# A change to a kernel

A Trainium2 kernel in Tile. Each change is traced through the code before it is run; then its result is given, and at the end why.

## The inputs

From the reference program:

~~~python
kernel_name = 'mk_adj_resnorm_d4_adj_512_0ef04c'
~~~

The reference program's inputs, by name, type and shape:

~~~text
x: float32 [128, 64, 512]
adj: float32 [128, 64, 64]
nodemask: bool [128, 64]
L0_gnn_W1: float32 [1024, 512]
L0_gnn_b1: float32 [1024]
L0_gnn_gamma: float32 [1024]
L0_gnn_beta: float32 [1024]
L0_gnn_W2: float32 [512, 1024]
L0_gnn_b2: float32 [512]
L1_gnn_w: float32 [512, 512]
L1_gnn_a: float32 [512]
L2_gnn_W1: float32 [512, 512]
L2_gnn_b1: float32 [512]
L2_gnn_W2: float32 [512, 512]
L2_gnn_b2: float32 [512]
L2_gnn_W3: float32 [512, 512]
L2_gnn_b3: float32 [512]
L3_gnn_W_qkv: float32 [512, 1536]
L3_gnn_W_out: float32 [512, 512]
L3_gnn_b_out: float32 [512]
~~~

## The kernel

This version passes the check below. Lines that stand in the diff are not repeated here, as marked.

~~~python
from contextlib import ExitStack
import concourse.bass as bass
import concourse.tile as tile
from concourse import mybir
# ... lines 5 to 10 stand in the diff
AX = mybir.AxisListType
P = 128
C = 64
D = 512
DH = 1024
# ... lines 16 to 22 stand in the diff
@with_exitstack
def kernel_body(
# ... lines 25 to 30 stand in the diff
    mask_col: bass.AP,
    mask_node: bass.AP,
    W1T: bass.AP,
    b1: bass.AP,
    gamma: bass.AP,
    beta: bass.AP,
    W2T: bass.AP,
    b2: bass.AP,
    w: bass.AP,
    a: bass.AP,
    gW1: bass.AP,
    gb1: bass.AP,
    gW2: bass.AP,
    gb2: bass.AP,
    gW3: bass.AP,
    gb3: bass.AP,
    Wqkv: bass.AP,
    Wout: bass.AP,
    bout: bass.AP,
    out: bass.AP,
):
    nc = tc.nc
    NT = x.shape[0]
    NPAIR = NT // P
# ... lines 55 to 67 stand in the diff
    nc.vector.tensor_add(identc, ident[:, 0:C], ident[:, C:P])
    bones = const.tile([P, 2, C], FP, name="bones")
# ... lines 70 to 191 stand in the diff
            0.0,
# ... lines 193 to 396 stand in the diff
        mx = small.tile([P, 8], FP, name=f"mx_{q}_{p}", tag="mx")
        nc.vector.reduce_max(mx, d, axis=AX.X)
        nc.vector.tensor_sub(d, d, bcast(mx, 8))
        nc.scalar.activation(d, d, AF.Exp)
        sm = small.tile([P, 8], FP, name=f"sum_{q}_{p}", tag="sum")
        nc.vector.reduce_sum(sm, d, axis=AX.X)
        nc.vector.reciprocal(sm, sm)
# ... lines 404 to 508 stand in the diff
    L3_gnn_W_qkv, L3_gnn_W_out, L3_gnn_b_out,
):
    import numpy as np
    import concourse.bacc as bacc
    from concourse.bass_utils import run_bass_kernel_spmd
    N, C_, D_ = np.shape(x)
    n_pair = N // 2
    mask = np.ascontiguousarray(nodemask).view(np.uint8)
# ... lines 517 to 522 stand in the diff
        mask_col=mask.reshape(n_pair, P).T,
        mask_node=mask.T,
        W1T=np.asarray(L0_gnn_W1).T,
        b1=L0_gnn_b1,
        gamma=L0_gnn_gamma,
        beta=L0_gnn_beta,
        W2T=np.asarray(L0_gnn_W2).T,
        b2=L0_gnn_b2,
        w=L1_gnn_w,
        a=L1_gnn_a,
        gW1=L2_gnn_W1,
        gb1=L2_gnn_b1,
        gW2=L2_gnn_W2,
        gb2=L2_gnn_b2,
        gW3=L2_gnn_W3,
        gb3=L2_gnn_b3,
        Wqkv=wqkv.reshape(D, 3 * D),
        Wout=L3_gnn_W_out,
        bout=L3_gnn_b_out,
    )
    nc = bacc.Bacc("TRN2", target_bir_lowering=False, num_devices=1)
    arrays, args = {}, {}
    for name, v in ins.items():
        v = np.ascontiguousarray(v)
        arrays[f"in_{name}_dram"] = v
        args[name] = nc.dram_tensor(
            f"in_{name}_dram", v.shape, mybir.dt.from_np(v.dtype), kind="ExternalInput"
        ).ap()
    args["out"] = nc.dram_tensor("out_0_dram", (N * C, D), FP, kind="ExternalOutput").ap()
    with tile.TileContext(nc) as tc:
        kernel_body(tc, **args)
    r = run_bass_kernel_spmd(nc, [arrays], core_ids=[0])
    return r.results[0]["out_0_dram"].reshape(N, C, D)
~~~

## The check

Each version is built for the chip and then run in the instruction-level simulator with its race detector on. The run must end, and the outputs must be finite and agree with the reference within bounds. A version can fail by a data race, a semaphore race, a deadlock, NaN or inf, wrong values, a read of memory that it has not written, or a refusal by the build. The simulator fills memory that was never written with NaN and refuses most reads of bytes that still belong to an earlier tile. Tile gives a tile its slot at its first write; tiles of one tag take their slots in the order in which the code first writes them, while other ready work may be reordered; a deadlock over slots is found when the kernel is built. The race detector takes semaphore waits and drains, with what follows from them, as order. Queue order serves between TensorE's matmuls and transposes, except in the row-tile case below; on another engine it does not order a compute instruction's write after an earlier compute instruction's read, whatever the distance. It also counts as data races, when nothing orders them, two engines on one PSUM bank and 32-partition quadrant, reads included; two matmuls from different row tiles of one tiling mode into one bank and quadrant; and two Pool instructions in which different Q7 cores both read or both write the same 16 partitions, the cores being counted from each operand's start partition. A wait on an engine's compute instruction covers its earlier compute instructions. Most reads of SBUF or PSUM bytes last written under another tensor's name are refused, padding included.

## Change 1, to the kernel above

~~~diff
--- before.py
+++ after.py
@@ -5,6 +5,7 @@
 from concourse.masks import make_identity
 from concourse._compat import with_exitstack
 FP = mybir.dt.float32
+FR = mybir.dt.float32r
 U8 = mybir.dt.uint8
 AF = mybir.ActivationFunctionType
 ALU = mybir.AluOpType
@@ -16,7 +17,6 @@
 HEADS = 8
 G = 4
 KD = D // P
-KH = DH // P
 EPS = 1e-5
 BIG = 3.4028234663852886e38
 LA = LD = LG = 0.33
@@ -25,6 +25,7 @@
     ctx: ExitStack,
     tc: tile.TileContext,
     x: bass.AP,
+    adj: bass.AP,
     adjT: bass.AP,
     mask_nat: bass.AP,
     mask_grp: bass.AP,
@@ -55,13 +56,24 @@
     NGRP = NPAIR // G
     SCALE = 64 ** -0.5
     const = ctx.enter_context(tc.tile_pool(name="const", bufs=1))
+    bias = ctx.enter_context(tc.tile_pool(name="bias", bufs=1))
+    wts = ctx.enter_context(tc.tile_pool(name="wts", bufs=12))
+    xp = ctx.enter_context(tc.tile_pool(name="xp", bufs=11))
+    k4 = ctx.enter_context(tc.tile_pool(name="k4", bufs=6))
+    k2 = ctx.enter_context(tc.tile_pool(name="k2", bufs=13))
     grp = ctx.enter_context(tc.tile_pool(name="grp", bufs=2))
-    xp = ctx.enter_context(tc.tile_pool(name="xp", bufs=8))
-    work = ctx.enter_context(tc.tile_pool(name="work", bufs=2))
-    small = ctx.enter_context(tc.tile_pool(name="small", bufs=4))
-    ps_mm = ctx.enter_context(tc.tile_pool(name="ps_mm", bufs=2, space=bass.MemoryType.PSUM))
-    ps_gt = ctx.enter_context(tc.tile_pool(name="ps_gt", bufs=2, space=bass.MemoryType.PSUM))
-    ps_pv = ctx.enter_context(tc.tile_pool(name="ps_pv", bufs=2, space=bass.MemoryType.PSUM))
+    small = ctx.enter_context(tc.tile_pool(name="small", bufs=6))
+    dram = ctx.enter_context(tc.tile_pool(name="dram", bufs=1, space=bass.MemoryType.DRAM))
+    psum = ctx.enter_context(tc.tile_pool(name="psum", bufs=8, space=bass.MemoryType.PSUM))
+    def sb2(shape, dt, name):
+        return k2.tile(shape, dt, name=name, tag="k2")
+    def sb4(shape, dt, name):
+        return k4.tile(shape, dt, name=name, tag="k4")
+    def bank(shape, name):
+        return psum.tile(shape, FP, name=name, tag="ps")
+    xd = [
+        [dram.tile([G * P, D], FP, name=f"xd{n}_{q}") for q in range(NGRP)] for n in range(2)
+    ]
     ident = const.tile([P, P], FP, name="ident")
     make_identity(nc, ident)
     identc = const.tile([P, C], FP, name="identc")
@@ -70,122 +82,109 @@
     nc.vector.memset(bones, 0.0)
     nc.vector.memset(bones[0:C, 0, :], 1.0)
     nc.vector.memset(bones[C:P, 1, :], 1.0)
-    ones = const.tile([P, P], FP, name="ones")
-    nc.vector.memset(ones, 1.0)
-    eps_t = const.tile([P, 1], FP, name="eps_t")
-    nc.vector.memset(eps_t, EPS)
-    def load_row(src, n, name, eng):
-        t = const.tile([P, n], FP, name=name)
-        eng.dma_start(out=t, in_=src.partition_broadcast(P))
+    mhalf = const.tile([P, 1], FP, name="mhalf")
+    nc.gpsimd.memset(mhalf, -0.5)
+    def block_diagonal(name):
+        t = const.tile([P, G, 2, C], FP, name=name)
+        nc.gpsimd.memset(t, 0.0)
         return t
-    def load_weight(src, kc, n, name, eng):
-        t = const.tile([P, kc, n], FP, name=name)
-        eng.dma_start(out=t, in_=src.rearrange("(c p) f -> p c f", p=P))
+    abds = [block_diagonal(f"abd{n}") for n in range(3)]
+    ebds = [block_diagonal(f"ebd{n}") for n in range(2)]
+    def load_abd(n, q):
+        t = abds[n % len(abds)]
+        src = adjT[q * 2 * G : (q + 1) * 2 * G].rearrange("(p g) e i -> g e p i", g=2)
+        for g in range(2):
+            nc.sync.dma_start(out=t[g * C : (g + 1) * C, :, g, :], in_=src[g])
         return t
-    def load_group(q):
-        atc = grp.tile([P, G, C], FP, name=f"atc_{q}", tag="atc")
+    def load_compact(src, q, name):
+        t = grp.tile([P, G, C], FP, name=f"{name}_{q}", tag=name)
         nc.sync.dma_start(
-            out=atc,
-            in_=adjT[q * 2 * G : (q + 1) * 2 * G].rearrange("(p g) e i -> (g e) p i", g=2),
+            out=t,
+            in_=src[q * 2 * G : (q + 1) * 2 * G].rearrange("(p g) e i -> (g e) p i", g=2),
         )
+        return t
+    def load_x(src, phase, q):
         xs = []
         for p in range(G):
-            xt = xp.tile([P, D], FP, name=f"x_{q}_{p}", tag="x")
-            t0 = (q * G + p) * P
-            nc.sync.dma_start(out=xt, in_=x[t0 : t0 + P, :])
+            xt = xp.tile([P, D], FP, name=f"x{phase}_{q}_{p}", tag="x")
+            nc.sync.dma_start(out=xt, in_=src[p * P : (p + 1) * P, :])
             xs.append(xt)
-        mj = grp.tile([P, 2 * G, C], U8, name=f"mj_{q}", tag="mj")
-        nc.sync.dma_start(
-            out=mj.rearrange("p g j -> p (g j)"),
-            in_=mask_nat[q].partition_broadcast(P),
-        )
-        mr = grp.tile([P, G, C], U8, name=f"mr_{q}", tag="mr")
-        for g in range(2):
-            nc.sync.dma_start(
-                out=mr[g * C : (g + 1) * C].rearrange("p a i -> p (a i)"),
-                in_=mask_grp[g, q * G * C : (q + 1) * G * C].partition_broadcast(C),
-            )
-        return atc, xs, mj, mr
-    loaded = {0: load_group(0)}
-    w1 = load_weight(W1T, KD, DH, "w1", nc.scalar)
-    b1_bc = load_row(b1, DH, "b1_bc", nc.gpsimd)
-    ga_bc = load_row(gamma, DH, "ga_bc", nc.gpsimd)
-    be_bc = load_row(beta, DH, "be_bc", nc.gpsimd)
-    b2_bc = load_row(b2, D, "b2_bc", nc.gpsimd)
-    w2 = load_weight(W2T, KH, D, "w2", nc.scalar)
-    ww = load_weight(w, KD, D, "ww", nc.gpsimd)
-    gw = [load_weight(t, KD, D, f"gw{n}", nc.scalar) for n, t in enumerate((gW1, gW2, gW3))]
-    gb = [load_row(t, D, f"gb{n}", nc.gpsimd) for n, t in enumerate((gb1, gb2, gb3))]
-    wqkv = load_weight(Wqkv, KD, 3 * D, "wqkv", nc.scalar)
-    wo = load_weight(Wout, KD, D, "wo", nc.gpsimd)
-    bo_bc = load_row(bout, D, "bo_bc", nc.gpsimd)
-    mcol8 = const.tile([P, NPAIR], U8, name="mcol8")
-    nc.gpsimd.dma_start(out=mcol8, in_=mask_col)
-    mcol = const.tile([P, NPAIR], FP, name="mcol")
-    nc.vector.tensor_copy(mcol, mcol8)
-    mi8 = const.tile([P, 2 * NPAIR], U8, name="mi8")
-    for h2 in range(2):
-        nc.gpsimd.dma_start(out=mi8[h2 * C : (h2 + 1) * C], in_=mask_node)
-    mi = const.tile([P, 2 * NPAIR], FP, name="mi")
-    nc.vector.tensor_copy(mi, mi8)
-    wa_bc = const.tile([P, D], FP, name="wa_bc")
-    def make_wa():
-        a_bc = work.tile([P, D], FP, name="a_bc", tag="sm")
-        nc.gpsimd.dma_start(out=a_bc, in_=a.partition_broadcast(P))
-        wa_col = small.tile([P, KD], FP, name="wa_col", tag="wa_col", bufs=1)
-        for c in range(KD):
-            prod = work.tile([P, D], FP, name=f"waprod_{c}", tag="g", bufs=4)
-            nc.vector.tensor_mul(prod, ww[:, c, :], a_bc)
-            nc.vector.reduce_sum(wa_col[:, c : c + 1], prod, axis=AX.X)
-        dg = work.tile([P, KD, P], FP, name="wa_diag", tag="g", bufs=4)
-        for c in range(KD):
-            nc.vector.tensor_scalar_mul(dg[:, c, :], ident, wa_col[:, c : c + 1])
-        wa_ps = ps_gt.tile([P, D], FP, name="wa_ps", tag="gt")
-        nc.tensor.matmul(wa_ps, ones, dg.rearrange("p c d -> p (c d)"), start=True, stop=True)
-        nc.scalar.copy(wa_bc, wa_ps)
-    def layer_norm(t, n, key):
-        k = n // 512
-        st = small.tile([P, k, 6], FP, name=f"st_{key}", tag=f"st{k}")
-        for c in range(k):
-            nc.vector.bn_stats(st[:, c, :], t[:, c * 512 : (c + 1) * 512])
+        return xs
+    def x_rows(q):
+        return x[q * G * P : (q + 1) * G * P, :]
+    def load_row(src, dst):
+        nc.gpsimd.dma_start(out=dst, in_=src.partition_broadcast(P))
+    def prep_weight(src, c0, name, store):
+        hi = wts.tile([P, KD, 512], FR, name=f"{name}_hi", tag="w")
+        lo = wts.tile([P, KD, 512], FR, name=f"{name}_lo", tag="w")
+        store[name] = (hi, lo)
+        sr = src.rearrange("(c p) f -> p c f", p=P)
+        raws = []
+        for h in range(2):
+            raw = sb4([P, 2, 512], FP, f"{name}_raw{h}")
+            nc.scalar.dma_start(out=raw, in_=sr[:, 2 * h : 2 * h + 2, c0 : c0 + 512])
+            raws.append(raw)
+        yield
+        for h in range(2):
+            cs = slice(2 * h, 2 * h + 2)
+            nc.scalar.copy(hi[:, cs, :], raws[h])
+            nc.vector.tensor_sub(lo[:, cs, :], raws[h], hi[:, cs, :].bitcast(FP))
+            yield
+    W = {}
+    def split(ps, shape, key):
+        hi = sb2(shape, FR, f"{key}_hi")
+        lo = sb2(shape, FR, f"{key}_lo")
+        nc.scalar.copy(hi, ps)
+        nc.vector.tensor_sub(lo, ps, hi.bitcast(FP))
+        return hi, lo
+    def rstd(mv, key):
+        rs = small.tile([P, 1], FP, name=f"rs_{key}", tag="rs")
+        nc.gpsimd.tensor_scalar(rs, mv[:, 1:2], EPS, None, ALU.add)
+        nc.gpsimd.tensor_tensor(rs, rs, mhalf, ALU.pow)
+        return rs
+    def layer_norm(t, key):
+        st = small.tile([P, 6], FP, name=f"st_{key}", tag="st")
+        nc.vector.bn_stats(st, t)
         mv = small.tile([P, 2], FP, name=f"mv_{key}", tag="mv")
-        nc.vector.bn_aggr(mv, st.rearrange("p c s -> p (c s)"))
-        rs = small.tile([P, 1], FP, name=f"rs_{key}", tag="rs")
-        nc.scalar.activation(rs, mv[:, 1:2], AF.Sqrt, bias=eps_t)
-        nc.vector.reciprocal(rs, rs)
+        nc.vector.bn_aggr(mv, st)
+        rs = rstd(mv, key)
         nc.vector.tensor_scalar(t, t, mv[:, 0:1], rs, ALU.subtract, ALU.mult)
     def graph_T(src, c0, mat, key):
-        ps = ps_gt.tile([P, 4, P], FP, name=f"gt_{key}", tag="gt")
+        ps = bank([P, 4, P], f"gt_{key}")
         for c in range(4):
             nc.tensor.matmul(
                 ps[:, c, :], src[:, (c0 + c) * P : (c0 + c + 1) * P], mat, start=True, stop=True
             )
-        t = work.tile([P, 4, P], FP, name=f"aT_{key}", tag="aT", bufs=5)
-        nc.scalar.copy(t, ps)
-        return t
-    def project(parts, wt, cols, key):
-        ps = ps_mm.tile([P, 512], FP, name=f"mm_{key}", tag="mm")
-        n = len(parts)
-        for c in range(n):
-            nc.tensor.matmul(ps, parts[c], wt[:, c, cols], start=(c == 0), stop=(c == n - 1))
-        return ps
-    def chunks(t):
-        return [t[:, c, :] for c in range(4)]
+        return split(ps, [P, 4, P], key)
+    def project(ps, parts, wname, first=True, last=True):
+        hi, lo = parts
+        whi, wlo = W[wname]
+        for c in range(4):
+            nc.tensor.matmul(ps, hi[:, c, :], whi[:, c, :], start=first and c == 0, stop=False)
+            nc.tensor.matmul(ps, hi[:, c, :], wlo[:, c, :], start=False, stop=False)
+        for c in range(4):
+            nc.tensor.matmul(ps, lo[:, c, :], whi[:, c, :], start=False, stop=last and c == 3)
     def bcast(t, n):
         return t.unsqueeze(2).to_broadcast([P, n, C])
-    def block_diag(dst, src, n):
-        for p in range(n):
-            nc.vector.tensor_mul(
-                dst[:, p],
-                src[:, p].unsqueeze(1).to_broadcast([P, 2, C]),
-                bones,
-            )
-    def prepare(q):
-        atc, xs, mj, mr = loaded[q]
-        abd = grp.tile([P, G, 2, C], FP, name=f"abd_{q}", tag="abd")
-        block_diag(abd, atc, G)
-        abd_p = [abd[:, p].rearrange("p g i -> p (g i)") for p in range(G)]
-        ht = work.tile([P, G, P], FP, name=f"ht_{q}", tag="ht", bufs=1)
+    def flat(t):
+        return t.rearrange("p g i -> p (g i)")
+    groups = {}
+    ngroup = [0]
+    def prologue0(q):
+        g = groups[0, q] = {}
+        n = ngroup[0]
+        ngroup[0] += 1
+        g["xs"] = load_x(x_rows(q), 0, q)
+        abd = load_abd(n, q)
+        nat = load_compact(adj, q, "nat")
+        wbc = grp.tile([P, G, C], FP, name=f"wbc_{q}", tag="e", bufs=1)
+        for gg in range(2):
+            first = adj[q * 2 * G : (q + 1) * 2 * G, 0, :].rearrange("(p g) e -> g p e", g=2)
+            nc.sync.dma_start(
+                out=wbc[gg * C : (gg + 1) * C], in_=first[gg].partition_broadcast(C)
+            )
+        yield
+        ht = sb2([P, G, P], FP, f"ht_{q}")
         nc.vector.tensor_scalar(
             ht.rearrange("p a t -> p (a t)"),
             abd.rearrange("p a g i -> p (a g i)"),
@@ -193,204 +192,186 @@
             None,
             ALU.not_equal,
         )
-        def guarded_inverse(dst, src, key):
-            gt0 = small.tile([P, G], FP, name=f"gt0_{key}", tag="gt0")
-            nc.vector.tensor_scalar(gt0, src, 0.0, None, ALU.is_gt)
-            safe = small.tile([P, G], FP, name=f"safe_{key}", tag="safe")
-            nc.vector.tensor_mul(safe, src, gt0)
-            nc.vector.tensor_sub(safe, safe, gt0)
-            nc.vector.tensor_scalar_add(safe, safe, 1.0)
-            nc.vector.reciprocal(safe, safe)
-            nc.vector.tensor_mul(dst, safe, gt0)
-        be = small.tile([P, G], FP, name=f"be_{q}", tag="be")
-        nc.vector.reduce_sum(be, ht, axis=AX.X)
-        beinv = small.tile([P, G], FP, name=f"beinv_{q}", tag="beinv")
-        guarded_inverse(beinv, be, f"be_{q}")
-        hb = work.tile([P, G, P], FP, name=f"hb_{q}", tag="pt")
+        sums = small.tile([P, 2, G], FP, name=f"sums_{q}", tag="sums")
+        nc.vector.reduce_sum(sums[:, 0, :], ht, axis=AX.X)
+        nc.vector.scalar_tensor_tensor(nat, nat, 0.0, wbc, ALU.not_equal, ALU.mult)
+        nc.vector.reduce_sum(sums[:, 1, :], nat, axis=AX.X)
+        gt0 = small.tile([P, 2, G], FP, name=f"gt0_{q}", tag="gt0")
+        nc.vector.tensor_scalar(gt0, sums, 0.0, None, ALU.is_gt)
+        inv = small.tile([P, 2, G], FP, name=f"inv_{q}", tag="inv")
+        nc.vector.tensor_mul(inv, sums, gt0)
+        nc.vector.tensor_sub(inv, inv, gt0)
+        nc.vector.tensor_scalar_add(inv, inv, 1.0)
+        nc.vector.reciprocal(inv, inv)
+        nc.vector.tensor_mul(inv, inv, gt0)
+        g["dinv"] = inv[:, 1, :]
+        yield
+        hb = sb2([P, G, P], FP, f"hb_{q}")
+        nc.vector.tensor_mul(hb, ht, inv[:, 0, :].unsqueeze(2).to_broadcast([P, G, P]))
+        ps = bank([P, G, P], f"sps_{q}")
         for p in range(G):
-            nc.vector.tensor_scalar_mul(hb[:, p, :], ht[:, p, :], beinv[:, p : p + 1])
-        s_ps = ps_gt.tile([P, G, P], FP, name=f"sps_{q}", tag="gt")
-        for p in range(G):
-            nc.tensor.matmul(s_ps[:, p, :], ht[:, p, :], hb[:, p, :], start=True, stop=True)
-        sm = grp.tile([P, G, P], FP, name=f"smat_{q}", tag="smat", bufs=1)
-        nc.scalar.copy(sm, s_ps)
-        wcol = small.tile([P, G], FP, name=f"wcol_{q}", tag="wcol")
-        nc.vector.tensor_add(wcol, abd[:, :, 0, 0], abd[:, :, 1, 0])
-        d_ps = ps_gt.tile([P, 2 * G], FP, name=f"dps_{q}", tag="gt")
-        for p in range(G):
-            nc.tensor.matmul(d_ps[:, p : p + 1], ht[:, p, :], wcol[:, p : p + 1], start=True, stop=True)
-            nc.tensor.matmul(d_ps[:, G + p : G + p + 1], abd_p[p], ones[:, 0:1], start=True, stop=True)
-        drow = grp.tile([P, 2 * G], FP, name=f"drow_{q}", tag="drow")
-        nc.vector.tensor_copy(drow, d_ps)
-        dinv = grp.tile([P, G], FP, name=f"dinv_{q}", tag="dinv")
-        guarded_inverse(dinv, drow[:, 0:G], f"d_{q}")
-        return dict(
-            xs=xs, atc=atc, abd=abd_p, sm=sm, dinv=dinv, rowsum=drow[:, G:],
-            mj=mj, mr=mr, ebd={}, r={}, hs={},
-        )
-    def prepare_masks(g, q):
-        neg = grp.tile([P, 2 * G, C], FP, name=f"neg_{q}", tag="neg", bufs=1)
-        nc.vector.tensor_mul(neg, g["mj"], bcast(mi[:, q * 2 * G : (q + 1) * 2 * G], 2 * G))
-        nc.vector.tensor_scalar(neg, neg, BIG, BIG, ALU.mult, ALU.subtract)
-        m2 = work.tile([P, G, C], FP, name=f"m2_{q}", tag="m2", bufs=1)
-        nc.vector.tensor_mul(m2, g["mr"], bcast(mcol[:, q * G : (q + 1) * G], G))
-        adt = grp.tile([P, G, C], FP, name=f"adt_{q}", tag="adt", bufs=1)
-        nc.scalar.activation(adt, g["atc"], AF.Exp, scale=-1.0)
-        nc.vector.tensor_scalar_mul(adt, adt, LD)
-        nc.vector.scalar_tensor_tensor(adt, g["atc"], LG, adt, ALU.mult, ALU.add)
-        nc.vector.tensor_mul(adt, adt, m2)
-        g["neg"], g["adt"] = neg, adt
-    def l0_a(g, q, p):
-        return graph_T(g["xs"][p], 0, g["sm"][:, p, :], f"l0_{q}_{p}")
-    def l0_b(g, q, p, aT):
-        xt, dinv = g["xs"][p], g["dinv"][:, p : p + 1]
-        h = work.tile([P, DH], FP, name=f"h_{q}_{p}", tag="h")
+            nc.tensor.matmul(ps[:, p, :], ht[:, p, :], hb[:, p, :], start=True, stop=True)
+        g["sm"] = grp.tile([P, G, P], FP, name=f"smat_{q}", tag="g2k")
+        nc.scalar.copy(g["sm"], ps)
+    def pair0(q, p):
+        g, key = groups[0, q], f"0_{q}_{p}"
+        xt, s, dinv = g["xs"][p], g["sm"][:, p, :], g["dinv"][:, p : p + 1]
+        aT = graph_T(xt, 0, s, f"a{key}")
+        nc.vector.scalar_tensor_tensor(xt, xt, 2.0, b2_bc, ALU.mult, ALU.add)
+        yield
+        h = sb4([P, DH], FP, f"h{key}")
+        st = small.tile([P, 2, 6], FP, name=f"sth_{key}", tag="sth")
         for n in range(2):
             cols = slice(n * 512, (n + 1) * 512)
-            ps = project(chunks(aT), w1, cols, f"l0w1_{q}_{p}_{n}")
+            ps = bank([P, 512], f"h{key}_{n}")
+            project(ps, aT, f"w1_{n}")
             nc.vector.scalar_tensor_tensor(h[:, cols], ps, dinv, b1_bc[:, cols], ALU.mult, ALU.add)
-        nc.scalar.activation(h, h, AF.Relu)
-        layer_norm(h, DH, f"h_{q}_{p}")
-        nc.vector.tensor_mul(h, h, ga_bc)
-        nc.vector.tensor_add(h, h, be_bc)
-        nc.vector.scalar_tensor_tensor(xt, xt, 2.0, b2_bc, ALU.mult, ALU.add)
-        return h
-    def l0_c(g, q, p, h):
-        s = g["sm"][:, p, :]
-        return chunks(graph_T(h, 0, s, f"l0h0_{q}_{p}")) + chunks(graph_T(h, 4, s, f"l0h1_{q}_{p}"))
-    def l0_d(g, q, p, hT):
-        xt, dinv = g["xs"][p], g["dinv"][:, p : p + 1]
-        ps = project(hT, w2, slice(0, D), f"l0w2_{q}_{p}")
+            nc.scalar.activation(h[:, cols], h[:, cols], AF.Relu)
+            nc.vector.bn_stats(st[:, n, :], h[:, cols])
+            if n == 0:
+                yield
+        mv = small.tile([P, 2], FP, name=f"mvh_{key}", tag="mv")
+        nc.vector.bn_aggr(mv, st.rearrange("p c s -> p (c s)"))
+        rs = rstd(mv, f"h{key}")
+        for n in range(2):
+            cols = slice(n * 512, (n + 1) * 512)
+            nc.vector.scalar_tensor_tensor(
+                h[:, cols], h[:, cols], mv[:, 0:1], ga_bc[:, cols], ALU.subtract, ALU.mult
+            )
+            nc.vector.scalar_tensor_tensor(
+                h[:, cols], h[:, cols], rs, be_bc[:, cols], ALU.mult, ALU.add
+            )
+        yield
+        hTs = [graph_T(h, 0, s, f"h0{key}")]
+        yield
+        hTs.append(graph_T(h, 4, s, f"h1{key}"))
+        yield
+        ps = bank([P, 512], f"y{key}")
+        project(ps, hTs[0], "w2_0", last=False)
+        yield
+        project(ps, hTs[1], "w2_1", first=False)
         nc.vector.scalar_tensor_tensor(xt, ps, dinv, xt, ALU.mult, ALU.add)
-        layer_norm(xt, D, f"l0_{q}_{p}")
-    def l1_sums(g, q, half):
-        key = f"{q}_{half}"
-        s2 = small.tile([P, 2], FP, name=f"s2_{key}", tag="s2")
-        for k in range(2):
-            prod = work.tile([P, D], FP, name=f"xwa_{key}_{k}", tag="g", bufs=4)
-            nc.vector.tensor_mul(prod, g["xs"][2 * half + k], wa_bc)
-            nc.vector.reduce_sum(s2[:, k : k + 1], prod, axis=AX.X)
-        e = work.tile([P, 2, C], FP, name=f"e_{key}", tag="m2", bufs=1)
-        nc.vector.tensor_mul(e, identc.unsqueeze(1).to_broadcast([P, 2, C]), bcast(s2, 2))
-        g["sums"] = s2, e
-    def l1_scores(g, q, half):
-        key = f"{q}_{half}"
-        s2, e = g.pop("sums")
-        ss = ps_gt.tile([P, 2, C], FP, name=f"ss_{key}", tag="gt")
+        layer_norm(xt, key)
+        nc.sync.dma_start(out=xd[0][q][p * P : (p + 1) * P, :], in_=xt)
+    def prologue1(q):
+        g = groups[1, q] = {}
+        n = ngroup[0]
+        ngroup[0] += 1
+        g["xs"] = load_x(xd[0][q], 1, q)
+        abd = load_abd(n, q)
+        ebd = ebds[n % len(ebds)]
+        nat = load_compact(adj, q, "nat")
+        yield
+        s = small.tile([P, G], FP, name=f"s_{q}", tag="s")
+        for p in range(G):
+            junk = sb2([P, D], FP, f"xwa_{q}_{p}")
+            nc.vector.scalar_tensor_tensor(
+                junk, g["xs"][p], 1.0, wa_bc, ALU.mult, ALU.mult, accum_out=s[:, p : p + 1]
+            )
+            if p % 2:
+                yield
+        e = grp.tile([P, G, C], FP, name=f"e_{q}", tag="e", bufs=1)
+        nc.vector.tensor_mul(e, identc.unsqueeze(1).to_broadcast([P, G, C]), bcast(s, G))
+        ss = bank([P, G, C], f"ss_{q}")
         nc.tensor.matmul(
-            ss.rearrange("p a i -> p (a i)"),
-            bones.rearrange("p g j -> p (g j)"),
-            e.rearrange("p a i -> p (a i)"),
-            start=True,
-            stop=True,
+            flat(ss), flat(bones), flat(e), start=True, stop=True
         )
-        t = work.tile([P, 2, C], FP, name=f"t_{key}", tag="t", bufs=1)
-        nc.vector.tensor_add(t, ss, bcast(s2, 2))
+        yield
+        t = grp.tile([P, G, C], FP, name=f"t_{q}", tag="t", bufs=1)
+        nc.vector.tensor_add(t, ss, bcast(s, G))
         nc.scalar.activation(t, t, AF.Tanh, scale=0.125)
+        yield
         nc.vector.scalar_tensor_tensor(t, t, 0.1, t, ALU.mult, ALU.max)
         nc.scalar.activation(t, t, AF.Exp, scale=8.0)
-        nc.vector.tensor_mul(t, t, g["atc"][:, 2 * half : 2 * half + 2])
-        if half == 0:
-            g["ebd_all"] = work.tile([P, G, 2, C], FP, name=f"ebd_{q}", tag="ht", bufs=1)
-        ebd = g["ebd_all"][:, 2 * half : 2 * half + 2]
-        block_diag(ebd, t, 2)
-        for k in range(2):
-            g["ebd"][2 * half + k] = ebd[:, k].rearrange("p g i -> p (g i)")
-    def l1_norm(g, q, half):
-        key = f"{q}_{half}"
-        r_ps = ps_gt.tile([P, 2], FP, name=f"rps_{key}", tag="gt")
-        for k in range(2):
-            nc.tensor.matmul(
-                r_ps[:, k : k + 1], g["ebd"][2 * half + k], ones[:, 0:1], start=True, stop=True
-            )
-        r = small.tile([P, 2], FP, name=f"r_{key}", tag="r")
-        nc.vector.reciprocal(r, r_ps)
-        nc.vector.tensor_mul(r, r, g["rowsum"][:, 2 * half : 2 * half + 2])
-        for k in range(2):
-            g["r"][2 * half + k] = r[:, k : k + 1]
-    def l1_a(g, q, p):
-        return graph_T(g["xs"][p], 0, g["ebd"][p], f"l1_{q}_{p}")
-    def l1_b(g, q, p, aT):
+        yield
+        for gg in range(2):
+            rows = slice(gg * C, (gg + 1) * C)
+            nc.vector.tensor_mul(ebd[rows, :, gg, :], t[rows], abd[rows, :, gg, :])
+        sums = small.tile([P, 2, G], FP, name=f"rsum_{q}", tag="rsum")
+        nc.vector.reduce_sum(sums[:, 0, :], nat, axis=AX.X)
+        nc.vector.tensor_mul(t, t, nat)
+        nc.vector.reduce_sum(sums[:, 1, :], t, axis=AX.X)
+        r = small.tile([P, G], FP, name=f"r_{q}", tag="r")
+        nc.vector.reciprocal(r, sums[:, 1, :])
+        nc.vector.tensor_mul(r, r, sums[:, 0, :])
+        g.update(r=r, abd=abd, ebd=ebd)
+    def pair1(q, p):
+        g, key = groups[1, q], f"1_{q}_{p}"
         xt = g["xs"][p]
-        ps = project(chunks(aT), ww, slice(0, D), f"l1w_{q}_{p}")
-        nc.vector.scalar_tensor_tensor(xt, ps, g["r"][p], xt, ALU.mult, ALU.add)
-        layer_norm(xt, D, f"l1_{q}_{p}")
-    def l2_a(g, q, p, n, h):
-        return graph_T(h, 0, g["abd"][p], f"l2_{q}_{p}_{n}")
-    def l2_b(g, q, p, n, aT):
-        xt = g["xs"][p]
-        ps = project(chunks(aT), gw[n], slice(0, D), f"l2w_{q}_{p}_{n}")
-        if n < 2:
-            h = work.tile([P, D], FP, name=f"g_{q}_{p}_{n}", tag="g", bufs=4)
-            nc.vector.tensor_add(h, ps, gb[n])
-            nc.scalar.activation(h, h, AF.Relu)
-            return h
-        nc.vector.tensor_add(xt, xt, gb[2])
+        abd, ebd = flat(g["abd"][:, p]), flat(g["ebd"][:, p])
+        aT = graph_T(xt, 0, ebd, f"e{key}")
+        yield
+        ps = bank([P, 512], f"e{key}")
+        project(ps, aT, "ww")
+        nc.vector.scalar_tensor_tensor(xt, ps, g["r"][:, p : p + 1], xt, ALU.mult, ALU.add)
+        layer_norm(xt, f"e{key}")
+        yield
+        h = xt
+        for n in range(3):
+            aT = graph_T(h, 0, abd, f"g{n}{key}")
+            if n == 0:
+                nc.vector.tensor_add(xt, xt, gb2_bc)
+            yield
+            ps = bank([P, 512], f"g{n}{key}")
+            project(ps, aT, f"gw{n}")
+            if n < 2:
+                h = sb2([P, D], FP, f"g{n}{key}")
+                nc.vector.tensor_add(h, ps, gb01_bc[:, n * D : (n + 1) * D])
+                nc.scalar.activation(h, h, AF.Relu)
+                yield
         nc.vector.tensor_add(xt, ps, xt)
-        layer_norm(xt, D, f"l2_{q}_{p}")
-        return None
-    def l3_qk(g, q, half):
-        key = f"{q}_{half}"
-        xT = work.tile([P, KD, 2 * P], FP, name=f"xT_{key}", tag="xT", bufs=1)
-        for n in range(2):
-            xt = g["xs"][2 * half + n]
-            ps = ps_gt.tile([P, KD, P], FP, name=f"xtp_{key}_{n}", tag="gt")
-            for c in range(KD):
-                nc.tensor.transpose(ps[:, c, :], xt[:, c * P : (c + 1) * P], ident)
-            nc.scalar.copy(xT[:, :, n * P : (n + 1) * P], ps)
-            nc.vector.tensor_add(xt, xt, bo_bc)
-        qk = []
-        for which in range(2):
-            t = work.tile([P, KD, 2 * P], FP, name=f"qk{which}_{key}", tag=f"qk{which}", bufs=1)
-            for hh in range(2):
-                ps = ps_mm.tile([P, 2, 2 * P], FP, name=f"qkp{which}_{key}_{hh}", tag="mm")
-                for k in range(2):
-                    col = which * D + (2 * hh + k) * P
-                    for c in range(KD):
-                        nc.tensor.matmul(
-                            ps[:, k, :],
-                            wqkv[:, c, col : col + P],
-                            xT[:, c, :],
-                            start=(c == 0),
-                            stop=(c == KD - 1),
-                        )
-                nc.scalar.copy(t[:, 2 * hh : 2 * hh + 2, :], ps)
-            qk.append(t)
-        return xT, qk[0], qk[1]
-    def l3_v(g, q, p, xT):
-        n = p % 2
-        ps = project(
-            [xT[:, c, n * P : (n + 1) * P] for c in range(KD)], wqkv, slice(2 * D, 3 * D), f"v_{q}_{p}"
+        layer_norm(xt, f"g{key}")
+        nc.sync.dma_start(out=xd[1][q][p * P : (p + 1) * P, :], in_=xt)
+    def prologue2(q):
+        g = groups[2, q] = {}
+        g["xs"] = load_x(xd[1][q], 2, q)
+        atc = load_compact(adjT, q, "nat")
+        mj = grp.tile([P, 2 * G, C], U8, name=f"mj_{q}", tag="mj")
+        nc.sync.dma_start(
+            out=mj.rearrange("p g j -> p (g j)"), in_=mask_nat[q].partition_broadcast(P)
         )
-        v = work.tile([P, D], FP, name=f"v_{q}_{p}", tag="v", bufs=2)
-        nc.scalar.copy(v, ps)
-        return v
-    def l3_scores(g, q, p, qT, kT):
-        n = p % 2
-        ps = ps_pv.tile([P, 2, 512], FP, name=f"dot_{q}_{p}", tag="pv")
+        mr = grp.tile([P, G, C], U8, name=f"mr_{q}", tag="mr")
+        for gg in range(2):
+            nc.sync.dma_start(
+                out=mr[gg * C : (gg + 1) * C].rearrange("p a i -> p (a i)"),
+                in_=mask_grp[gg, q * G * C : (q + 1) * G * C].partition_broadcast(C),
+            )
+        yield
+        neg = grp.tile([P, 2 * G, C], FP, name=f"neg_{q}", tag="g2k")
+        nc.vector.tensor_mul(neg, mj, bcast(mi[:, q * 2 * G : (q + 1) * 2 * G], 2 * G))
+        nc.vector.tensor_scalar(neg, neg, BIG, BIG, ALU.mult, ALU.subtract)
+        yield
+        m2 = grp.tile([P, G, C], FP, name=f"m2_{q}", tag="e", bufs=1)
+        nc.vector.tensor_mul(m2, mr, bcast(mcol[:, q * G : (q + 1) * G], G))
+        adt = grp.tile([P, G, C], FP, name=f"adt_{q}", tag="adt")
+        nc.scalar.activation(adt, atc, AF.Exp, scale=-1.0)
+        yield
+        nc.vector.tensor_scalar_mul(adt, adt, LD)
+        nc.vector.scalar_tensor_tensor(adt, atc, LG, adt, ALU.mult, ALU.add)
+        nc.vector.tensor_mul(adt, adt, m2)
+        g.update(neg=neg, adt=adt)
+    def scores(g, q, p, n, qT, kT):
+        pss = [bank([P, 512], f"dot{h2}_{q}_{p}") for h2 in range(2)]
         for hc in range(4):
             for gg in range(2):
                 t0, c0 = n * P + gg * C, (2 * hc + gg) * C
                 for h2 in range(2):
                     rows = slice(h2 * C, (h2 + 1) * C)
                     nc.tensor.matmul(
-                        ps[rows, h2, c0 : c0 + C],
+                        pss[h2][rows, c0 : c0 + C],
                         qT[rows, hc, t0 : t0 + C],
                         kT[rows, hc, t0 : t0 + C],
                         start=True,
                         stop=True,
                     )
-        d = work.tile([P, 8, C], FP, name=f"sm_{q}_{p}", tag="sm")
+        d = sb2([P, 8, C], FP, f"sm_{q}_{p}")
         for h2 in range(2):
             rows = slice(h2 * C, (h2 + 1) * C)
             nc.vector.scalar_tensor_tensor(
                 d[rows].rearrange("p (c g) j -> p c (g j)", g=2),
-                ps[rows, h2, :].rearrange("p (c t) -> p c t", c=4),
+                pss[h2][rows, :].rearrange("p (c t) -> p c t", c=4),
                 SCALE,
-                g["neg"][rows, 2 * p : 2 * p + 2, :]
-                .rearrange("p g j -> p (g j)")
-                .unsqueeze(1)
-                .to_broadcast([C, 4, P]),
+                flat(g["neg"][rows, 2 * p : 2 * p + 2, :]).unsqueeze(1).to_broadcast([C, 4, P]),
                 ALU.mult,
                 ALU.add,
             )
@@ -404,105 +385,239 @@
         nc.vector.tensor_scalar_mul(sm, sm, LA)
         nc.vector.tensor_mul(d, d, bcast(sm, 8))
         return d
-    def l3_attnT(g, q, p, d):
-        ps = ps_gt.tile([P, 8, C], FP, name=f"ptp_{q}_{p}", tag="gt")
+    def attnT(g, q, p, d):
+        ps = bank([P, 8, C], f"ptp_{q}_{p}")
         for hc in range(4):
             nc.tensor.transpose(
-                ps[:, 2 * hc : 2 * hc + 2, :].rearrange("p a i -> p (a i)"),
-                d[:, 2 * hc : 2 * hc + 2, :].rearrange("p a j -> p (a j)"),
-                ident,
-            )
-        pt = work.tile([P, 8, C], FP, name=f"pt_{q}_{p}", tag="pt")
+                flat(ps[:, 2 * hc : 2 * hc + 2, :]), flat(d[:, 2 * hc : 2 * hc + 2, :]), ident
+            )
+        pt = sb2([P, 8, C], FP, f"pt_{q}_{p}")
         nc.vector.tensor_add(pt, ps, g["adt"][:, p].unsqueeze(1).to_broadcast([P, 8, C]))
         return pt
-    def l3_pv(g, q, p, pt, v):
-        ps = ps_pv.tile([P, 2, 512], FP, name=f"pv_{q}_{p}", tag="pv")
+    def attn_v(q, p, pt, v):
+        pss = [bank([P, 4, C], f"pv{gg}_{q}_{p}") for gg in range(2)]
         for hc in range(4):
             for h2 in range(2):
                 hd = 2 * hc + h2
                 for gg in range(2):
                     rows = slice(gg * C, (gg + 1) * C)
                     nc.tensor.matmul(
-                        ps[h2 * C : (h2 + 1) * C, gg, hc * C : (hc + 1) * C],
+                        pss[gg][h2 * C : (h2 + 1) * C, hc, :],
                         v[rows, hd * C : (hd + 1) * C],
                         pt[rows, hd, :],
                         start=True,
                         stop=True,
                     )
-        oT = work.tile([P, 4, P], FP, name=f"oT_{q}_{p}", tag="aT", bufs=5)
+        hi = sb2([P, 4, P], FR, f"oT_{q}_{p}_hi")
+        lo = sb2([P, 4, P], FR, f"oT_{q}_{p}_lo")
         for gg in range(2):
-            nc.scalar.copy(
-                oT[:, :, gg * C : (gg + 1) * C],
-                ps[:, gg, 0 : 4 * C].rearrange("p (c i) -> p c i", i=C),
-            )
-        return oT
-    def l3_out(g, q, p, oT):
-        xt = g["xs"][p]
-        ps = project(chunks(oT), wo, slice(0, D), f"wo_{q}_{p}")
-        nc.vector.tensor_add(xt, ps, xt)
-        layer_norm(xt, D, f"l3_{q}_{p}")
-        t0 = (q * G + p) * P
-        nc.sync.dma_start(out=out[t0 : t0 + P, :], in_=xt)
-    def skewed(first, second):
-        held, done = first(0), []
-        for p in range(G):
-            ahead = first(p + 1) if p + 1 < G else None
-            done.append(second(p, held))
-            held = ahead
-        return done
-    def l0_first(g, q, p):
-        g["hs"][p] = l0_b(g, q, p, l0_a(g, q, p))
-    def layers_0_to_2(g, q):
-        for p in range(G):
-            if p + 1 < G:
-                l0_first(g, q, p + 1)
-            hT = l0_c(g, q, p, g["hs"].pop(p))
-            if p == 2:
-                l1_scores(g, q, 0)
-            l0_d(g, q, p, hT)
-            if q == 0 and p == 0:
-                make_wa()
-            if p % 2:
-                l1_sums(g, q, p // 2)
-        l1_norm(g, q, 0)
-        ts = [l1_a(g, q, p) for p in (0, 1)]
-        l1_b(g, q, 0, ts[0])
-        l1_scores(g, q, 1)
-        l1_b(g, q, 1, ts[1])
-        l1_norm(g, q, 1)
-        ts = [l1_a(g, q, p) for p in (2, 3)]
-        l1_b(g, q, 2, ts[0])
-        l1_b(g, q, 3, ts[1])
-        h = g["xs"]
-        for n in range(3):
-            h = skewed(
-                lambda p, n=n, h=h: l2_a(g, q, p, n, h[p]), lambda p, t, n=n: l2_b(g, q, p, n, t)
-            )
-    def layer_3(g, q):
-        ahead = None
-        for half in range(2):
-            xT, qT, kT = l3_qk(g, q, half)
-            ps = (2 * half, 2 * half + 1)
-            ds = [l3_scores(g, q, p, qT, kT) for p in ps]
-            vs = [l3_v(g, q, p, xT) for p in ps]
-            if half == 1 and q + 1 < NGRP:
-                ahead = prepare(q + 1)
-            pts = [l3_attnT(g, q, p, d) for p, d in zip(ps, ds)]
-            oTs = [l3_pv(g, q, p, pt, v) for p, pt, v in zip(ps, pts, vs)]
-            if ahead is not None:
-                l0_first(ahead, q + 1, 0)
-            for p, oT in zip(ps, oTs):
-                l3_out(g, q, p, oT)
-        return ahead
-    g = prepare(0)
-    l0_first(g, 0, 0)
-    for q in range(NGRP):
-        if q + 1 < NGRP:
-            loaded[q + 1] = load_group(q + 1)
-        prepare_masks(g, q)
-        layers_0_to_2(g, q)
-        g = layer_3(g, q)
-        del loaded[q]
+            t = slice(gg * C, (gg + 1) * C)
+            nc.scalar.copy(hi[:, :, t], pss[gg])
+            nc.vector.tensor_sub(lo[:, :, t], pss[gg], hi[:, :, t].bitcast(FP))
+        return hi, lo
+    def duo2(q, half):
+        g, key = groups[2, q], f"2_{q}_{half}"
+        pairs = (2 * half, 2 * half + 1)
+        xhi = sb4([P, KD, 2 * P], FR, f"xhi{key}")
+        xlo = sb4([P, KD, 2 * P], FR, f"xlo{key}")
+        for n, p in enumerate(pairs):
+            xt = g["xs"][p]
+            ps = bank([P, KD, P], f"xtp{key}_{n}")
+            for c in range(KD):
+                nc.tensor.transpose(ps[:, c, :], xt[:, c * P : (c + 1) * P], ident)
+            cols = slice(n * P, (n + 1) * P)
+            nc.scalar.copy(xhi[:, :, cols], ps)
+            nc.vector.tensor_sub(xlo[:, :, cols], ps, xhi[:, :, cols].bitcast(FP))
+            nc.vector.tensor_add(xt, xt, bo_bc)
+        yield
+        qk = []
+        for which in range(2):
+            whi, wlo = W[("wq", "wk")[which]]
+            t = sb4([P, KD, 2 * P], FP, f"qk{which}{key}")
+            for hh in range(2):
+                ps = bank([P, 2, 2 * P], f"qkp{which}{key}_{hh}")
+                for k in range(2):
+                    f = slice((2 * hh + k) * P, (2 * hh + k + 1) * P)
+                    o = ps[:, k, :]
+                    for c in range(KD):
+                        nc.tensor.matmul(o, whi[:, c, f], xhi[:, c, :], start=(c == 0), stop=False)
+                        nc.tensor.matmul(o, wlo[:, c, f], xhi[:, c, :], start=False, stop=False)
+                    for c in range(KD):
+                        nc.tensor.matmul(
+                            o, whi[:, c, f], xlo[:, c, :], start=False, stop=(c == KD - 1)
+                        )
+                nc.scalar.copy(t[:, 2 * hh : 2 * hh + 2, :], ps)
+                yield
+            qk.append(t)
+        ds, vs = [], []
+        for n, p in enumerate(pairs):
+            ds.append(scores(g, q, p, n, *qk))
+            cols = slice(n * P, (n + 1) * P)
+            ps = bank([P, 512], f"v{key}_{n}")
+            project(ps, (xhi[:, :, cols], xlo[:, :, cols]), "wv")
+            v = sb2([P, D], FP, f"v{key}_{n}")
+            nc.scalar.copy(v, ps)
+            vs.append(v)
+            yield
+        pts = []
+        for p, d in zip(pairs, ds):
+            pts.append(attnT(g, q, p, d))
+            yield
+        oTs = []
+        for p, pt, v in zip(pairs, pts, vs):
+            oTs.append(attn_v(q, p, pt, v))
+            yield
+        for n, (p, oT) in enumerate(zip(pairs, oTs)):
+            xt = g["xs"][p]
+            ps = bank([P, 512], f"wo{key}_{n}")
+            project(ps, oT, "wo")
+            nc.vector.tensor_add(xt, ps, xt)
+            layer_norm(xt, f"{key}_{n}")
+            t0 = (q * G + p) * P
+            nc.sync.dma_start(out=out[t0 : t0 + P, :], in_=xt)
+            if n == 0:
+                yield
+    b2_bc = bias.tile([P, D], FP, name="b2_bc", tag="b2k")
+    bias4 = [bias.tile([P, DH], FP, name=f"bias4_{n}", tag="b4k", bufs=3) for n in range(3)]
+    b1_bc, ga_bc, be_bc = bias4
+    wa_bc = const.tile([P, D], FP, name="wa_bc")
+    mcol = const.tile([P, NPAIR], FP, name="mcol")
+    mi = const.tile([P, 2 * NPAIR], FP, name="mi")
+    def load_masks():
+        mcol8 = const.tile([P, NPAIR], U8, name="mcol8")
+        nc.gpsimd.dma_start(out=mcol8, in_=mask_col)
+        mi8 = const.tile([P, 2 * NPAIR], U8, name="mi8")
+        for h2 in range(2):
+            nc.gpsimd.dma_start(out=mi8[h2 * C : (h2 + 1) * C], in_=mask_node)
+        yield
+        nc.vector.tensor_copy(mcol, mcol8)
+        nc.vector.tensor_copy(mi, mi8)
+    def make_wa():
+        a_bc = sb2([P, D], FP, "a_bc")
+        load_row(a, a_bc)
+        yield
+        wa_col = small.tile([P, KD], FP, name="wa_col", tag="wa_col", bufs=1)
+        raw = sb4([P, 2, 512], FP, "wa_raw")
+        for h in range(2):
+            nc.gpsimd.dma_start(
+                out=raw, in_=w.rearrange("(c p) f -> p c f", p=P)[:, 2 * h : 2 * h + 2, :]
+            )
+            yield
+            for c in range(2):
+                nc.vector.tensor_mul(raw[:, c, :], raw[:, c, :], a_bc)
+            nc.vector.reduce_sum(wa_col[:, 2 * h : 2 * h + 2], raw, axis=AX.X)
+            yield
+        dg = sb2([P, KD, P], FP, "wa_diag")
+        for c in range(KD):
+            nc.vector.tensor_scalar_mul(dg[:, c, :], ident, wa_col[:, c : c + 1])
+        ones = sb2([P, P], FP, "ones")
+        nc.vector.memset(ones, 1.0)
+        ps = bank([P, D], "wa_ps")
+        nc.tensor.matmul(ps, ones, dg.rearrange("p c d -> p (c d)"), start=True, stop=True)
+        nc.scalar.copy(wa_bc, ps)
+        yield
+    def run(gen):
+        for _ in gen:
+            pass
+    side = []
+    def step_side():
+        if side:
+            try:
+                next(side[0])
+            except StopIteration:
+                side.pop(0)
+    def finish(gen):
+        while gen in side:
+            step_side()
+    prologues = [prologue0, prologue1, prologue2]
+    pending = {}
+    def queue_group(ph, q):
+        pending[ph, q] = prologues[ph](q)
+        side.append(pending[ph, q])
+    order = [(ph, q) for ph in range(3) for q in range(NGRP)]
+    units = []
+    for n, (ph, q) in enumerate(order):
+        if ph < 2:
+            for p in range(G):
+                units.append((n, p, lambda ph=ph, q=q, p=p: (pair0, pair1)[ph](q, p)))
+        else:
+            for half in range(2):
+                units.append((n, half, lambda q=q, half=half: duo2(q, half)))
+    NU = [G * NGRP, 2 * G * NGRP]
+    GAP = (2, 2, 6)
+    queue_group(0, 0)
+    finish(pending[0, 0])
+    load_row(b1, b1_bc)
+    load_row(b2, b2_bc)
+    load_row(gamma, ga_bc)
+    load_row(beta, be_bc)
+    run(prep_weight(W1T, 0, "w1_0", W))
+    for args in ((W1T, 512, "w1_1"), (W2T[0:512], 0, "w2_0"), (W2T[512:1024], 0, "w2_1")):
+        gen = prep_weight(*args, W)
+        pending[args[2]] = gen
+        side.append(gen)
+    side.append(make_wa())
+    side.append(load_masks())
+    for args in ((w, 0, "ww"), (gW1, 0, "gw0")):
+        side.append(prep_weight(*args, W))
+    events = {}
+    def at(unit, stage, fn):
+        events.setdefault((unit, stage), []).append(fn)
+    late = {}
+    def after_w1():
+        for args in ((gW2, 0, "gw1"), (gW3, 0, "gw2")):
+            side.append(prep_weight(*args, W))
+        late["gb01"] = bias.tile([P, DH], FP, name="gb01_bc", tag="b4k", bufs=3)
+        late["gb2"] = bias.tile([P, D], FP, name="gb2_bc", tag="b4k", bufs=3)
+        for n, s in enumerate((gb1, gb2)):
+            load_row(s, late["gb01"][:, n * D : (n + 1) * D])
+        load_row(gb3, late["gb2"])
+    def before_p2():
+        for args in ((Wqkv, 0, "wq"), (Wqkv, 512, "wk")):
+            side.append(prep_weight(*args, W))
+        late["bo"] = bias.tile([P, D], FP, name="bo_bc", tag="b2k")
+        load_row(bout, late["bo"])
+    def wv_wo():
+        for args in ((Wqkv, 1024, "wv"), (Wout, 0, "wo")):
+            side.append(prep_weight(*args, W))
+    at(NU[0] - 1, 2, after_w1)
+    at(NU[0] + 8, 0, before_p2)
+    at(NU[1] - 1, 3, wv_wo)
+    active = []
+    nxt, since = 0, 99
+    while nxt < len(units) or active:
+        if nxt < len(units):
+            n, p, make = units[nxt]
+            ph = order[n][0]
+            load = sum((1, 1, 2)[order[units[u][0]][0]] for u, _, _ in active)
+            if since >= GAP[ph] and load + (1, 1, 2)[ph] <= 4:
+                if p == 0:
+                    finish(pending[order[n]])
+                if p == 1 and n + 1 < len(order):
+                    queue_group(*order[n + 1])
+                active.append([nxt, 0, make()])
+                nxt += 1
+                since = 0
+        since += 1
+        for item in list(active):
+            u, stage, gen = item
+            if nxt and u == 0 and stage == 2:
+                finish(pending["w1_1"])
+            if u == 0 and stage == 4:
+                finish(pending["w2_0"])
+                finish(pending["w2_1"])
+            if "gb01" in late:
+                gb01_bc, gb2_bc = late["gb01"], late["gb2"]
+            if "bo" in late:
+                bo_bc = late["bo"]
+            try:
+                next(gen)
+                item[1] += 1
+            except StopIteration:
+                active.remove(item)
+            for fn in events.pop((u, stage), ()):
+                fn()
+            step_side()
 def kernel(
     x, adj, nodemask, L0_gnn_W1, L0_gnn_b1, L0_gnn_gamma, L0_gnn_beta, L0_gnn_W2, L0_gnn_b2,
     L1_gnn_w, L1_gnn_a, L2_gnn_W1, L2_gnn_b1, L2_gnn_W2, L2_gnn_b2, L2_gnn_W3, L2_gnn_b3,
@@ -517,6 +632,7 @@
     wqkv = np.asarray(L3_gnn_W_qkv).reshape(D, HEADS, 3, D // HEADS).transpose(0, 2, 1, 3)
     ins = dict(
         x=np.asarray(x).reshape(N * C, D),
+        adj=np.asarray(adj),
         adjT=np.asarray(adj).transpose(0, 2, 1),
         mask_nat=mask.reshape(n_pair // G, G * P),
         mask_grp=mask.reshape(n_pair, 2, C).transpose(1, 0, 2).reshape(2, n_pair * C),
~~~

### Trace

1. The hunks, in order.
 - Alias `FR` (float32r) is added, `KH` goes, and input `adj` is added here and in the host dictionary.
 - Pools: `xp` 8 to 11, new `bias`, `wts` (12), `k4` (6), `k2` (13) and a DRAM pool; `work` goes; `small` 4 to 6; one PSUM pool of 8 slots, tag `ps`.
 - `ones`, `eps_t` and the resident weights leave `const`; `mhalf`, three `abds` and two `ebds` enter.
 - Weights become hi/lo float32r pairs under tag `w`; `project` runs three products per chunk.
 - Phases 0, 1 and 2 become generators with DRAM spills `xd`. `scores` and `attn_v` use one bank per half.
 - A scheduler loop with `side`, `events` and `finish` replaces the straight layer order.

2. PSUM space. Each `bank` tile is at most 512 fp32, 2 KiB, one bank; eight slots make 16 KiB, the whole of a partition's PSUM. This fits.

3. Bank conflicts. In `scores`, `rows` gives the row tile (h2 0 or 1) and the output goes to `pss[h2][rows, ...]`, so each row tile has its own bank. In `attn_v` the contraction rows follow gg and the output is `pss[gg]`, again one bank per row tile. The column halves h2 lie in different quadrants. No two row tiles meet in one bank.

4. Accumulation groups. `project` on w1 starts with `start=first and c == 0` and stops on the last lo product. For w2, the first call has `last=False` and the second `first=False`, both on the same `ps` slice. Only one group is open in that bank. In `duo2`, `ps[:, k, :]` for k=0 finishes before k=1 starts; the second start clears bits over the whole bank, but k=0 adds nothing more. The Trainium skill's PSUM page says clearing touches bits, not data, so k=0's sums stay.

5. Do the weight slots hold? Each pair takes 2 of 12. w1_0, w1_1, w2_0, w2_1, ww and gw0 fill 12. gw1 and gw2 need the four w1 slots; `at(NU[0] - 1, 2, after_w1)` fires after the third `next` of the last `pair0`. The first trip ends after `graph_T`, the second uses w1_0, and the third uses w1_1 and then ga and be. The releases are therefore traced before the new writes. wq and wk take the w2 slots at unit NU[0]+8, after phase 0. wv and wo take those of ww and gw0 after stage 3 of the last `pair1`, where `project(ps, aT, "gw0")` has run. This order closes.

6. Bias slots: `gb01_bc` and `gb2_bc` replace b1 and gamma in `b4k` after the same stage 2. `bo_bc` replaces `b2_bc` in phase 1, when no `pair0` is left. The names `gb01_bc`, `gb2_bc` and `bo_bc` are assigned in `kernel_body` before the closures read them, by the `late` lines ahead of `next(gen)`.

7. Who writes the block-diagonal zeros? `nc.gpsimd.memset(t, 0.0)` writes all of `abds` and `ebds`; the DMAs and `tensor_mul(ebd[rows, :, gg, :], ...)` replace only the diagonal blocks, so off-diagonal bytes stay zero through reuse. The inputs and output of that multiply all start at partition 0 or all at 64, one quadrant.

8. `rstd` runs on Pool: `mv`, `rs` and `mhalf` are in SBUF, and each Q7 core reads back its own partitions. Tile adds the waits from VectorE. No PSUM operand reaches Pool. That `pow` is accepted there is a point on which the Trainium skill does not say.

9. k4 liveness. With `GAP` 2, two `h` tiles overlap, plus two raws or `wa_raw`: four of six. A duo holds xhi, xlo and two qk tiles until its scores and v steps; the next starts six or more trips later. Raw tiles of a weight still queued could press on this, but their release is traced by the next steps of the same generator. No certain cycle appears.

10. SBUF space. The resident weights were about 96 KiB and stay 96 KiB in `wts`, while other pools grew. Is the total near the limit? The language's account and the Trainium skill's SBUF page both leave 224 - 16 KiB, about 212992 bytes per partition. Sum in bytes:
 - `wts` 12 x 8192 = 98304; `xp` 11 x 2048 = 22528; `k4` 6 x 4096 = 24576; `k2` 13 x 2048 = 26624. Together 172032.
 - `bias`: `b2k` 2048 + `b4k` 3 x 4096 = 14336. Running 186368.
 - `grp`: nat 2048, e 1024, g2k 4096, t 1024, mj 1024, mr 512, adt 2048 = 11776. Running 198144.
 - `const`: ident 512, identc 256, bones 512, mhalf 32, abds 6144, ebds 4096, wa_bc 2048 = 13600. Running 211744.
 - `small`: eleven tags of 32 and `sth` of 64 make 416; 416 x 6 = 2496, plus `wa_col` 32 = 2528. Running 214272.
 - Four mask tiles add at least 128: 214400 or more.

11. The total is over 212992 by at least 1408 bytes. Could rounding explain it? Without the 32-byte padding the `small` tags sum to 308 x 6 = 1848 plus 16, which saves 664 bytes, and `mhalf` saves 28; the sum is still above 213500. Could pools share space? All are entered through `ctx.enter_context` and live together to the end.

12. Does the same count agree with the version before? There: weights 98304, bias rows 22528, small constants 1824, wa 2048, `xp` 16384, `work` 54784, `grp` 12928, `small` 1824, which is 210624 plus masks. That lies below 212992 as long as the masks stay under 2368 bytes, so the passing code is consistent with the limit, and the new total is not.

13. Weighing. PSUM banks, accumulation order, slot hand-over and the zero blocks all close. The remaining fault is the SBUF sum, met while the kernel is built, before any instruction runs, on every schedule. Its margin is small, and the limit is stated as approximate, so some doubt stays. The forecast is that the build refuses the kernel for lack of SBUF space.

Verdict before the run: the build refuses it (chance of passing: 36 in 100).

### Result

The version was refused by the build.

~~~text
ValueError: Not enough space for pool "small" with 2.46875 kb per partition, max_allocated=0 in MemoryType.SB. There was 0.125 kb per partition left
  Pool allocated at kernel.py:65
  line 669, in kernel: kernel_body(tc, **args)
~~~

## Trying a fix

Step 10 found this fault. Its `small` total of 2528 bytes is the message's 2.46875 kb; only 0.125 kb, 128 bytes, was left. The repair must free 2400 bytes. Two of `k2`'s 2048-byte slots give 4096, without touching the `abds` rotation or `xp`.

~~~diff
--- before.py
+++ after.py
@@ -61,5 +61,5 @@
     xp = ctx.enter_context(tc.tile_pool(name="xp", bufs=11))
     k4 = ctx.enter_context(tc.tile_pool(name="k4", bufs=6))
-    k2 = ctx.enter_context(tc.tile_pool(name="k2", bufs=13))
+    k2 = ctx.enter_context(tc.tile_pool(name="k2", bufs=11))
     grp = ctx.enter_context(tc.tile_pool(name="grp", bufs=2))
     small = ctx.enter_context(tc.tile_pool(name="small", bufs=6))
~~~

`small` now fits with 1696 bytes to spare. The new risk is a slot deadlock in `k2`. Counted in program order, overlapping `pair0` or `pair1` units hold at most eight slots, the side generator adds at most two, and two duos hold about six, so eleven suffice. What remains is a fault that the refusal hid, such as Pool's `pow`, a tile name used twice, or a race. Chance of passing: 77 in 100.

The patched version passed the check.

The run confirms the fit and shows `k2` with 11 slots free of deadlock, and that Pool's `pow`, races and names raise no objection; the patched version was not run on a chip. The patch cures the fault and gives up two spare `k2` slots. "two duos hold about six" is loose: six trips apart, they hold four. `small` at fewer `bufs` gives some bytes too, but at most 2080, too few alone.

## Why change 1 failed

The rule comes from the message: a pool must fit in what the SBUF pools entered before it leave in a partition, and `small` is entered after the other SBUF pools. The kernel before the change stayed inside because its pools summed to 210624 bytes plus masks, by the count of step 12.

On a chip. The build refuses this version, so no program exists and nothing reaches a chip.

The trace in hindsight. Step 10 decided it, and steps 11 and 12 hold beside it. The overrun of "at least 1408 bytes" in step 11 was a lower bound, since the mask bytes were counted at their least; the message gives 2400. Step 10 rested on an approximate limit, which step 13 marked as a doubt; the result settles that the build lacks the space. Step 9's slot count was left without a full trace, and step 8 left `pow` on Pool open; the patched version keeps both the `k4` pool and `pow` and passes the check.

To carry over. When a change adds or enlarges pools, tags or `bufs` in a kernel that nearly fills SBUF, add up every tag times its `bufs`, padding included, and compare with the usable partition bytes. Do this before looking at finer hazards, since a shortfall of one pool stops the build.
